# A change to a kernel

A Trainium2 kernel in raw Bass. Each change is traced through the code before it is run; then its result is given, and at the end why.

## The inputs

From the reference program:

~~~python
kernel_name = 'mk_macaron_d1_jaxref_r8_ae8249'
_drawn_inputs = setup_inputs
def setup_inputs(seed: int=0):
    np.random.seed(seed)
    _w = jnp.asarray
    def _L0_attn_setup():
        import jax, jax.numpy as jnp
        import numpy as np
        B, L, H, U = (4, 512, 128, 128)
        key = jax.random.key(seed)
        k0, k1, k2, k3 = jax.random.split(key, 4)
        inputs = jax.random.normal(k0, (B, L, H), dtype=jnp.float32)
        W_rkv = jax.random.normal(k1, (H, 3 * U), dtype=jnp.float32) / np.sqrt(H)
        b_rkv = jnp.zeros((3 * U,), dtype=jnp.float32)
        W_o = jax.random.normal(k2, (U, H), dtype=jnp.float32) / np.sqrt(U)
        b_o = jnp.zeros((H,), dtype=jnp.float32)
        r_min, r_max = (0.9, 0.999)
        u = jax.random.uniform(k3, (U,), dtype=jnp.float32)
        nu_log = jnp.log(-0.5 * jnp.log(u * (r_max ** 2 - r_min ** 2) + r_min ** 2))
        gamma_log = jnp.zeros((U,), dtype=jnp.float32)
        return {'inputs': inputs, 'W_rkv': W_rkv, 'b_rkv': b_rkv, 'W_o': W_o, 'b_o': b_o, 'nu_log': nu_log, 'gamma_log': gamma_log}
    _L0_attn_in = _L0_attn_setup()
    def _L0_ffn_setup():
        import jax, jax.numpy as jnp
        import numpy as np
        EPS = 1e-06
        N_EXPERTS = 8
        def _rms_norm(x, scale, eps=EPS):
            mean_sq = jnp.mean(x.astype(jnp.float32) ** 2, axis=-1, keepdims=True)
            s = scale.astype(jnp.float32) * jax.lax.rsqrt(mean_sq + eps)
            return x * s.astype(x.dtype)
        def _dist2(x, y):
            nx = jnp.sum(x ** 2, axis=-1)[..., :, None]
            ny = jnp.sum(y ** 2, axis=-1)[..., None, :]
            return nx + ny - 2.0 * (x @ y.T)
        key = jax.random.key(seed)
        ks = jax.random.split(key, 5)
        dim, hidden, E = (128, 256, N_EXPERTS)
        x = jax.random.normal(ks[0], (4, 256, dim), dtype=jnp.float32)
        scale = jnp.ones((dim,), dtype=jnp.float32)
        centroids = jax.random.normal(ks[1], (E, dim), dtype=jnp.float32)
        up_w = jax.random.normal(ks[2], (E, dim, hidden * 2), dtype=jnp.float32) * dim ** (-0.5)
        down_w = jax.random.normal(ks[3], (E, hidden, dim), dtype=jnp.float32) * hidden ** (-0.5)
        return {'x': x, 'scale': scale, 'centroids': centroids, 'up_w': up_w, 'down_w': down_w}
    _L0_ffn_in = _L0_ffn_setup()
    _d = {'L0_attn_inputs': _L0_attn_in['inputs'], 'L0_attn_W_rkv': _L0_attn_in['W_rkv'], 'L0_attn_b_rkv': _L0_attn_in['b_rkv'], 'L0_attn_W_o': _L0_attn_in['W_o'], 'L0_attn_b_o': _L0_attn_in['b_o'], 'L0_attn_nu_log': _L0_attn_in['nu_log'], 'L0_attn_gamma_log': _L0_attn_in['gamma_log'], 'L0_ffn_scale': _L0_ffn_in['scale'], 'L0_ffn_centroids': _L0_ffn_in['centroids'], 'L0_ffn_up_w': _L0_ffn_in['up_w'], 'L0_ffn_down_w': _L0_ffn_in['down_w']}
    _x0 = _d['L0_attn_inputs']
    _d['L0_attn_inputs'] = jax.random.normal(jax.random.fold_in(jax.random.key(seed), 1), (8, 512, 128), dtype=_x0.dtype)
    del _x0
    return _d
def setup_inputs(seed=0):
    import zlib
    import numpy as np
    out = dict(_drawn_inputs(seed))
    spreads = {'L0_attn_b_rkv': (0.0, 0.1),
     'L0_attn_b_o': (0.0, 0.1),
     'L0_attn_gamma_log': (0.0, 2.0),
     'L0_ffn_scale': (1.0, 0.2)}
    factors = {}
    for name, (base, spread) in spreads.items():
        noise = np.random.default_rng([zlib.crc32(name.encode()), seed]).standard_normal(out[name].shape)
        drawn = base * np.exp(spread * noise) if base else spread * noise
        out[name] = jnp.asarray(drawn.astype(out[name].dtype))
    for name, factor in factors.items():
        out[name] = (out[name] * factor).astype(out[name].dtype)
    return out
~~~

## The kernel

This version passes the check below. Parts that the changes do not touch are left out, as marked.

~~~python
import concourse.bass as bass
import numpy as np
from concourse import mybir
from contextlib import ExitStack
F32 = mybir.dt.float32
F32R = mybir.dt.float32r
BF16 = mybir.dt.bfloat16
I32 = mybir.dt.int32
ALU = mybir.AluOpType
ACT = mybir.ActivationFunctionType
AX = mybir.AxisListType
P = 128
B, L, D = 8, 512, 128
E, HID = 8, 256
TOKENS = B * L
TILES = TOKENS // P
BT = L // P
SLOT_TILES = TILES + E - 1
FFNS = 2
LN_EPS, RMS_EPS, DEN_EPS = 1e-5, 1e-6, 1e-6
GATHER_BUFS = 6
XT_BUFS = 3
HT_BUFS = 3
HID_BUFS = 3
OUT_GROUP = 3
OUT_BUFS = 2 * OUT_GROUP
OUT_GROUPS = SLOT_TILES // OUT_GROUP
X_GROUPS = 2
X_TILES = TILES // X_GROUPS
DEPTH = 4
class Counter:
    def __init__(self, engine, sem):
        self.engine, self.sem, self.n = engine, sem, 0
    def mark(self, instruction):
        instruction.then_inc(self.sem, 1)
        self.n += 1
        return self.n
    def after(self, n):
        self.engine.wait_ge(self.sem, n)
def macaron(nc, x_in, w_rkv, b_rkv, w_o, b_o, nu_log, gamma_log, ffn_scale, centroids, up_w, down_w, out):
    xn_dram = [nc.dram_tensor(f"xn_scratch_{f}", (TOKENS, D), F32, kind="Internal").ap() for f in range(FFNS)]
    y_dram = [nc.dram_tensor(f"y_scratch_{f}", (SLOT_TILES * P, D), F32, kind="Internal").ap() for f in range(FFNS)]
# ... lines 43 to 46 left out
    with ExitStack() as ctx:
        def sb(name, shape, dt=F32):
            return ctx.enter_context(nc.sbuf_tensor(name, shape, dt))
        def pb(name):
            return ctx.enter_context(nc.psum_tensor(name, [P, 512], F32))
        def sem(name):
            return ctx.enter_context(nc.semaphore(name))
        x = sb("x", [P, TILES, D])
        xn = sb("xn", [P, TILES, D])
        up_raw = sb("up_raw", [P, E, 2 * HID])
        down_raw = sb("down_raw", [P, E, 2, D])
        up_hi = sb("up_hi", [P, E * 2 * HID], F32R)
        up_lo = sb("up_lo", [P, E * 2 * HID], F32R)
        down_half = sb("down_half", [P, E * 2 * D])
        wrkv = sb("wrkv", [D, 3 * P])
        wo = sb("wo", [P, D])
        den_eps = sb("den_eps", [P, 1])
        bo_row = sb("bo_row", [1, BT, D])
        cent = sb("cent", [E, D])
        cent_t = sb("cent_t", [D, E])
        cent_sq = sb("cent_sq", [D, E])
        cent_rhs = sb("cent_rhs", [D, E])
        cnorm = sb("cnorm", [P, E])
        cols = sb("cols", [P, 8])
        nu_c, gam_c, scale_c, br_c, bk_c, bv_c = (cols[:, i:i + 1] for i in range(6))
        lam = sb("lam", [P, 1])
        gamma = sb("gamma", [P, 1])
        neg_br = sb("neg_br", [P, 1])
        col_tmp = sb("col_tmp", [P, 2])
        lam_row = sb("lam_row", [P, L])
        ident = sb("ident", [P, P])
        ones_f = sb("ones_f", [P, TILES * E])
        ones_b = sb("ones_b", [P, P], BF16)
        before = sb("before", [P, P], BF16)
# ... lines 81 to 90 left out
        rows = [row_stats(f"rows{i}", 2, BT) for i in range(2)]
# ... lines 92 to 120 left out
        xt_hi = sb("xt_hi", [P, XT_BUFS, P], F32R)
        xt_lo = sb("xt_lo", [P, XT_BUFS, P], F32R)
        silu = sb("silu", [P, 2, HID])
        hid = sb("hid", [P, HID_BUFS, HID])
        ht = sb("ht", [P, HT_BUFS, 2 * P])
        y_out = sb("y_out", [P, OUT_BUFS, D])
        xa = sb("xa", [P, 2, BT, D])
        xa_t = sb("xa_t", [D, 2, L])
        ex_r = sb("ex_r", [P, L])
        ex_r1 = sb("ex_r1", [P, 2, L])
        ex_k = sb("ex_k", [P, 2, L])
        gk = sb("gk", [P, 2, L])
        kv = sb("kv", [P, L])
        u_kv = sb("u_kv", [P, L])
        u_k = sb("u_k", [P, 2, L])
        num = sb("num", [P, 2, L])
        den = sb("den", [P, L])
        den_r = sb("den_r", [P, 2, L])
        inv = sb("inv", [P, 2, L])
        gate_t = sb("gate_t", [P, 2, L])
        tr = [pb(f"tr{i}") for i in range(2)]
        up_ps = [pb(f"up_ps{i}") for i in range(2)]
        ht_ps = [pb(f"ht_ps{i}") for i in range(2)]
        y_ps = [pb(f"y_ps{i}") for i in range(2)]
        score_ps, rank_ps = y_ps
        r_ps, k_ps, v_ps, att_ps = up_ps[0], up_ps[1], (ht_ps[0], rank_ps), ht_ps[1]
        x_loaded = [sem(f"x_loaded{b}") for b in range(B)]
        cols_loaded = sem("cols_loaded")
        attw_loaded = sem("attw_loaded")
        up_loaded = sem("up_loaded")
        down_loaded = sem("down_loaded")
        const_made = sem("const_made")
        cent_made = sem("cent_made")
        pe_setup = sem("pe_setup")
        act_setup = sem("act_setup")
        dve_setup = sem("dve_setup")
# ... lines 157 to 203 left out
        @block.sync
        def _(sp):
            for b in range(B):
                sp.dma_start(x[:, BT * b:BT * (b + 1), :], x_tiles[:, BT * b:BT * (b + 1), :]).then_inc(x_loaded[b], 16)
            sp.dma_start(up_raw[:, :, :], up_w.rearrange("e d h -> d e h")).then_inc(up_loaded, 16)
            sp.dma_start(down_raw[:, :, :, :], down_w.rearrange("e (c p) d -> p e c d", p=P)).then_inc(down_loaded, 16)
            sp.dma_start(wrkv[:, :], w_rkv).then_inc(attw_loaded, 16)
            sp.dma_start(wo[:, :], w_o).then_inc(attw_loaded, 16)
            for t in range(BT):
                sp.dma_start(bo_row[:, t, :], b_o.rearrange("(a d) -> a d", a=1)).then_inc(attw_loaded, 16)
            for f in range(FFNS):
                for b in range(B):
                    sp.wait_ge(xn_ready, B * f + b + 1)
                    if f == 0:
                        sp.wait_ge(xn_act_ready, b + 1)
                    sp.dma_start(xn_tiles[f][:, BT * b:BT * (b + 1), :],
                                 xn[:, BT * b:BT * (b + 1), :]).then_inc(xn_stored, 16)
                for g in range(OUT_GROUPS):
                    sp.wait_ge(y_ready, SLOT_TILES * f + OUT_GROUP * (g + 1))
                    s = OUT_GROUP * (g % 2)
                    sp.dma_start(y_tiles[f][:, OUT_GROUP * g:OUT_GROUP * (g + 1), :],
                                 y_out[:, s:s + OUT_GROUP, :]).then_inc(y_stored[g % 2], 16)
            for b in range(B):
                sp.wait_ge(y_gathered[b], 2 * 16 * BT)
                sp.dma_start(out_tiles[:, BT * b:BT * (b + 1), :],
                             x[:, BT * b:BT * (b + 1), :]).then_inc(out_stored, 16)
            sp.wait_ge(out_stored, 16 * B)
        @block.gpsimd
        def _(pool):
# ... lines 233 to 249 left out
            pool.tensor_tensor(up_lo[:, :], up_raw[:, :, :].rearrange("p e h -> p (e h)"),
                               up_hi[:, :].bitcast(F32), ALU.subtract).then_inc(up_lo_ready, 1)
            def gather_y(f, t):
                if t % BT == 0:
                    pool.wait_ge(base_ready, B * f + t // BT + 1)
                pool.indirect_dma_start(x[:, t, :], None, y_dram[f],
                                        bass.IndirectOffsetOnAxis(ap=pos_i[:, t:t + 1], axis=0),
                                        compute_op=ALU.add).then_inc(y_gathered[t // BT], 16)
            def denominator(b):
                pool.wait_ge(u_k_ready, b + 1)
                pool.wait_ge(ex_ready, b + 1)
                step.after(step.mark(pool.tensor_tensor(den[:, :], u_k[:, b % 2, :], gk[:, b % 2, :], ALU.add)))
                if b >= 2:
                    pool.wait_ge(inv_ready, b - 1)
                pool.tensor_tensor(den_r[:, b % 2, :], den[:, :], ex_r1[:, b % 2, :], ALU.mult).then_inc(den_ready, 1)
            def gated(b):
                pool.wait_ge(inv_ready, b + 1)
                if b >= 2:
                    pool.wait_ge(att_done, b - 1)
                pool.tensor_tensor(gate_t[:, b % 2, :], num[:, b % 2, :], inv[:, b % 2, :], ALU.mult).then_inc(gate_ready, 1)
            for f in range(FFNS):
                pool.wait_ge(route_ready, f + 1)
# ... lines 272 to 300 left out
        def _(act):
            step = Counter(act, act_step)
            act.dma_start(cent[:, :], centroids).then_inc(cols_loaded, 16)
            for src, dst in ((ffn_scale, scale_c), (nu_log, nu_c), (gamma_log, gam_c),
                             (b_rkv[0:P], br_c), (b_rkv[P:2 * P], bk_c), (b_rkv[2 * P:3 * P], bv_c)):
                act.dma_start(dst, src.rearrange("(p a) -> p a", a=1)).then_inc(cols_loaded, 16)
            act.wait_ge(cols_loaded, 16 * 7)
            act.preload_act_table_set("natural_log_exp_and_others")
            a = step.mark(nc.scalar.activation(col_tmp[:, 0:1], nu_c, ACT.Exp))
            nc.scalar.activation(col_tmp[:, 1:2], nu_c, ACT.Exp, bias=gam_c).then_inc(act_setup, 1)
            step.after(a)
            nc.scalar.activation(lam[:, :], col_tmp[:, 0:1], ACT.Exp, scale=-1.0).then_inc(act_setup, 1)
            nc.scalar.mul(neg_br[:, :], br_c, -1.0).then_inc(act_setup, 1)
            act.wait_ge(cent_made, 1)
            nc.scalar.activation(cent_sq[:, :], cent_t[:, :], ACT.Square).then_inc(act_setup, 1)
            def transposed_copy(f, b):
                n = B * f + b
                act.wait_ge(xn_transposed, n + 1)
                if n >= 2:
                    act.wait_ge(scored, n - 1)
                nc.scalar.copy(xn_t[:, n % 2, :], (tr[1] if f else tr[n % 2])[:, :]).then_inc(xn_t_ready, 1)
            def base(f, b):
                act.wait_ge(xn_ready, B * f + b + 1)
                for t in range(BT * b, BT * (b + 1)):
                    last = nc.scalar.activation(x[:, t, :], x[:, t, :], ACT.Identity,
                                                bias=base_b[:, t:t + 1], scale=base_s[:, t:t + 1])
                last.then_inc(base_ready, 1)
# ... lines 328 to 331 left out
            def experts(f):
                def x_hi(j):
                    n = SLOT_TILES * f + j
                    act.wait_ge(xt_transposed, n + 1)
                    if n >= XT_BUFS:
                        act.wait_ge(up_done, n - XT_BUFS + 1)
                    nc.scalar.activation(xt_hi[:, n % XT_BUFS, :], tr[n % 2][:, 0:P], ACT.Copy,
                                         scale=scale_c).then_inc(xt_hi_ready, 1)
                def gate(j):
                    n = SLOT_TILES * f + j
                    act.wait_ge(up_done, n + 1)
                    if n >= 2:
                        act.wait_ge(hid_ready, n - 1)
                    nc.scalar.activation(silu[:, n % 2, :], up_ps[n % 2][:, HID:2 * HID], ACT.Silu).then_inc(silu_ready, 1)
                def h_copy(j):
                    n = SLOT_TILES * f + j
                    act.wait_ge(ht_transposed, n + 1)
                    if n >= HT_BUFS:
                        act.wait_ge(down_done, n - HT_BUFS + 1)
                    nc.scalar.copy(ht[:, n % HT_BUFS, :], ht_ps[n % 2][:, 0:2 * P]).then_inc(ht_ready, 1)
                x_hi(0)
                x_hi(1)
                for j in range(SLOT_TILES + 2):
                    if j < SLOT_TILES:
                        gate(j)
                    if j + 2 < SLOT_TILES:
                        x_hi(j + 2)
                    if j >= 2:
                        h_copy(j - 2)
            for g in range(X_GROUPS):
                seed(g, first_rows[g])
                act.wait_ge(rows_ready, g + 1)
                r = first_rows[g]
                for i in range(1, X_TILES, 2):
                    t = X_TILES * g + i
                    last = nc.scalar.activation(xn[:, t, :], x[:, t, :], ACT.Identity,
                                                bias=r["bias"][:, 1, i:i + 1], scale=r["val"][:, 1, i:i + 1])
                    if t % BT == BT - 1:
                        last.then_inc(xn_act_ready, 1)
            for b in range(B):
                transposed_copy(0, b)
            act.wait_ge(up_loaded, 16)
            nc.scalar.copy(up_hi[:, :], up_raw[:, :, :].rearrange("p e h -> p (e h)")).then_inc(up_hi_ready, 1)
            act.wait_ge(down_loaded, 16)
            nc.scalar.mul(down_half[:, :], down_raw[:, :, :, :].rearrange("p e c d -> p (e c d)"), 0.5).then_inc(down_ready, 1)
            for b in range(B):
                base(0, b)
            act.preload_act_table_set("silu_and_others")
            experts(0)
            act.preload_act_table_set("natural_log_exp_and_others")
            def keys(b):
                act.wait_ge(rkv_done, b + 1)
                if b >= 2:
                    act.wait_ge(kv_ready, b - 1)
                    act.wait_ge(u_k_ready, b - 1)
                    act.wait_ge(den_ready, b - 1)
                a = step.mark(nc.scalar.activation(ex_k[:, b % 2, :], k_ps[:, :], ACT.Exp, bias=bk_c))
                c = step.mark(nc.scalar.activation(ex_r[:, :], r_ps[:, :], ACT.Exp, bias=neg_br[:, :], scale=-1.0))
                step.after(a)
                nc.scalar.activation(gk[:, b % 2, :], ex_k[:, b % 2, :], ACT.Identity, bias=den_eps[:, :], scale=gamma[:, :])
                step.after(c)
                nc.scalar.activation(ex_r1[:, b % 2, :], ex_r[:, :], ACT.Identity, bias=1.0).then_inc(ex_ready, 1)
            def normalise(i):
                r = rows[i % 2]
                act.wait_ge(rows_ready, X_GROUPS + i + 1)
                if i < B:
                    if i >= 2:
# ... lines 399 to 409 left out
            for i in range(B + DEPTH):
# ... lines 411 to 414 left out
                if i < B:
                    act.wait_ge(xa_transposed, i + 1)
                    if i >= 2:
                        act.wait_ge(rkv_done, i - 1)
                    nc.scalar.copy(xa_t[:, i % 2, :], tr[0][:, :]).then_inc(xa_t_ready, 1)
                if i >= DEPTH:
                    transposed_copy(1, i - DEPTH)
# ... lines 422 to 426 left out
        def _(dve):
            step = Counter(dve, dve_step)
            v = nc.vector
            def row_moments(r, k, i, t):
                return v.bn_stats(r["stats"][:, k, i, :], x[:, t, :])
            def rows_1(r, after):
                s = r["stats"]
                step.after(after)
                step.mark(v.tensor_tensor(r["mean"][:, :, :], s[:, :, :, 1], s[:, :, :, 4], ALU.add))
                step.mark(v.tensor_tensor(r["diff"][:, :, :], s[:, :, :, 1], s[:, :, :, 4], ALU.subtract))
                return step.mark(v.tensor_tensor(r["var"][:, :, :], s[:, :, :, 2], s[:, :, :, 5], ALU.add))
            def rows_2(r, after):
                step.after(after)
                step.mark(v.tensor_scalar(r["mean"][:, :, :], r["mean"][:, :, :], 0.5, None, ALU.mult))
                return step.mark(v.scalar_tensor_tensor(r["diff"][:, :, :], r["diff"][:, :, :], 0.25, r["diff"][:, :, :],
                                                        ALU.mult, ALU.mult))
            def rows_3(r, after):
                step.after(after)
                return step.mark(v.scalar_tensor_tensor(r["var"][:, :, :], r["var"][:, :, :], 1.0 / D, r["diff"][:, :, :],
                                                        ALU.mult, ALU.add))
            def rows_4(r, after):
                step.after(after)
                return step.mark(v.tensor_scalar(r["arg"][:, 0:r["kinds"], :], r["var"][:, :, :], LN_EPS, None, ALU.add))
            def rows_5(r, after):
                k = r["kinds"]
                step.after(after)
                v.scalar_tensor_tensor(r["arg"][:, k, :], r["arg"][:, k - 1, :], RMS_EPS, r["var"][:, k - 1, :],
                                       ALU.mult, ALU.add).then_inc(args_ready, 1)
            def rows_6(n, r):
                dve.wait_ge(seed_ready, n + 1)
                return step.mark(v.tensor_tensor(r["tmp"][:, :, :], r["val"][:, :, :], r["val"][:, :, :], ALU.mult))
            def rows_7(r, after):
                step.after(after)
                return step.mark(v.scalar_tensor_tensor(r["tmp"][:, :, :], r["tmp"][:, :, :], -0.5, r["arg"][:, :, :],
                                                        ALU.mult, ALU.mult))
            def rows_8(r, after):
                step.after(after)
                return step.mark(v.scalar_tensor_tensor(r["val"][:, :, :], r["tmp"][:, :, :], 1.5, r["val"][:, :, :],
                                                        ALU.add, ALU.mult))
# ... lines 466 to 477 left out
            def route(f):
                by_token = "p e t -> p t e"
                dve.wait_ge(scored, B * (f + 1))
                step.after(step.mark(v.tensor_tensor(
                    score[:, :, :].rearrange(by_token), score_ps[:, 0:TILES * E].rearrange("p (t e) -> p t e", e=E),
                    cnorm[:, :].unsqueeze(1).to_broadcast([P, TILES, E]), ALU.subtract)))
                step.after(step.mark(v.tensor_reduce(best[:, :], score[:, :, :].rearrange(by_token), axis=AX.X, op=ALU.max)))
                wide = best[:, :].unsqueeze(1).to_broadcast([P, E, TILES])
                step.after(step.mark(v.tensor_tensor(code[:, :, :], score[:, :, :], wide, ALU.is_ge)))
                step.after(step.mark(v.tensor_tensor(code[:, :, :], code[:, :, :], rank_code[:, :, :], ALU.mult)))
                step.after(step.mark(v.tensor_reduce(best[:, :], code[:, :, :].rearrange(by_token), axis=AX.X, op=ALU.max)))
                v.tensor_tensor(onehot[:, :, :], code[:, :, :], wide, ALU.is_equal).then_inc(onehot_ready, 1)
                dve.wait_ge(ranks_ready, f + 1)
                total = rank_ps[:, TILES * E:2 * TILES * E]
                csum2 = csum[:, :, :].rearrange("p e t -> p (e t)")
                slot2 = slot[:, :, :].rearrange("p e t -> p (e t)")
                step.after(step.mark(v.tensor_tensor_scan(csum2, ones_f[:, :], total, 0.0, ALU.mult, ALU.add)))
                step.mark(v.tensor_copy(starts[:, 1:E + 1], csum[:, :, TILES - 1]))
                step.after(step.mark(v.tensor_tensor(slot2, csum2, total, ALU.subtract)))
                step.mark(v.tensor_tensor(slot2, slot2, rank_ps[:, 0:TILES * E], ALU.add))
                step.after(step.mark(v.tensor_tensor(count[:, :], starts[:, 1:E + 1], starts[:, 0:E], ALU.subtract)))
                step.after(step.mark(v.tensor_scalar(tiles_i[:, :], count[:, :], float(P - 1), None, ALU.add)))
                step.after(step.mark(v.tensor_scalar(tiles_i[:, :], tiles_i[:, :], 7, None, ALU.arith_shift_right)))
                step.after(step.mark(v.tensor_copy(tiles_f[:, :], tiles_i[:, :])))
                step.after(step.mark(v.tensor_tensor_scan(tile_end[:, :], ones_f[:, 0:E], tiles_f[:, :], 0.0,
                                                          ALU.mult, ALU.add)))
                step.after(step.mark(v.tensor_tensor(pad[:, :], tile_end[:, :], tiles_f[:, :], ALU.subtract)))
                step.after(step.mark(v.scalar_tensor_tensor(pad[:, :], pad[:, :], float(P), starts[:, 0:E],
                                                            ALU.mult, ALU.subtract)))
                step.after(step.mark(v.tensor_tensor(slot[:, :, :], slot[:, :, :],
                                                     pad[:, :].unsqueeze(2).to_broadcast([P, E, TILES]), ALU.add)))
                step.after(step.mark(v.tensor_tensor(slot2, slot2, onehot[:, :, :].rearrange("p e t -> p (e t)"), ALU.mult)))
                step.after(step.mark(v.tensor_reduce(pos[:, :], slot[:, :, :].rearrange(by_token), axis=AX.X, op=ALU.add)))
                step.after(step.mark(v.tensor_copy(pos_i[:, :], pos[:, :])))
                step.mark(v.tensor_scalar(hi_i[:, :], pos_i[:, :], 7, None, ALU.arith_shift_right))
                step.after(step.mark(v.tensor_scalar(lo_i[:, :], pos_i[:, :], P - 1, None, ALU.bitwise_and)))
                step.mark(v.tensor_copy(hi_f[:, :], hi_i[:, :]))
                step.after(step.mark(v.tensor_copy(lo_f[:, :], lo_i[:, :])))
                step.after(step.mark(v.tensor_tensor(
                    in_tile[:, :, :], iota_tile[:, :].unsqueeze(1).to_broadcast([P, TILES, SLOT_TILES]),
                    hi_f[:, :].unsqueeze(2).to_broadcast([P, TILES, SLOT_TILES]), ALU.is_equal)))
                step.mark(v.tensor_tensor(tok_id[:, :, 0, :], in_tile[:, :, :], iota_tok_tile[:, :, :], ALU.mult))
                step.after(step.mark(v.tensor_scalar(tok_id[:, :, 1, :], in_tile[:, :, :], iota_part[:, :], None, ALU.mult)))
                for t in range(TILES):
                    v.tensor_scalar(in_slot[:, t, :], iota_slot[:, :], lo_f[:, t:t + 1], None,
                                    ALU.is_equal).then_inc(in_slot_ready, 1)
                step.after(step.mark(v.tensor_tensor(
                    past[:, :, :], iota_tile[0:1, :].unsqueeze(2).to_broadcast([1, SLOT_TILES, E]),
                    tile_end[0:1, :].unsqueeze(1).to_broadcast([1, SLOT_TILES, E]), ALU.is_ge)))
                step.after(step.mark(v.tensor_reduce(exp_f[:, :], past[:, :, :], axis=AX.X, op=ALU.add)))
                step.after(step.mark(v.tensor_scalar(exp_i[:, :], exp_f[:, :], float(E - 1), None, ALU.min)))
                dve.wait_ge(src_summed, f + 1)
                v.tensor_copy(src_tok[:, :], tr[0][:, 0:SLOT_TILES]).then_inc(route_ready, 1)
            def experts(f):
                def x_lo(j):
                    n = SLOT_TILES * f + j
                    dve.wait_ge(xt_hi_ready, n + 1)
                    v.scalar_tensor_tensor(xt_lo[:, n % XT_BUFS, :], tr[n % 2][:, 0:P], scale_c,
                                           xt_hi[:, n % XT_BUFS, :].bitcast(F32), ALU.mult, ALU.subtract
                                           ).then_inc(xt_lo_ready, 1)
                def hidden(j):
                    n = SLOT_TILES * f + j
                    dve.wait_ge(silu_ready, n + 1)
                    if n >= HID_BUFS:
                        dve.wait_ge(ht_transposed, n - HID_BUFS + 1)
                    v.tensor_tensor(hid[:, n % HID_BUFS, :], up_ps[n % 2][:, 0:HID], silu[:, n % 2, :], ALU.mult).then_inc(hid_ready, 1)
                def y_copy(j):
                    n = SLOT_TILES * f + j
                    dve.wait_ge(down_done, n + 1)
                    g = j // OUT_GROUP
                    if j % OUT_GROUP == 0 and OUT_GROUPS * f + g >= 2:
                        per = [sum(1 for k in range(OUT_GROUPS) if k % 2 == s) for s in range(2)]
                        dve.wait_ge(y_stored[g % 2], 16 * (per[g % 2] * f + g // 2))
                    s = OUT_GROUP * (g % 2) + j % OUT_GROUP
                    v.tensor_copy(y_out[:, s, :], y_ps[n % 2][:, 0:D]).then_inc(y_ready, 1)
                x_lo(0)
                x_lo(1)
                for j in range(SLOT_TILES + 3):
                    if j < SLOT_TILES:
                        hidden(j)
                    if j + 2 < SLOT_TILES:
                        x_lo(j + 2)
                    if j >= 3:
                        y_copy(j - 3)
            dve.wait_ge(pe_setup, 1)
            v.tensor_copy(cent_t[:, :], tr[0][:, 0:E]).then_inc(cent_made, 1)
            dve.wait_ge(cent_made, 1)
            dve.wait_ge(cols_loaded, 16 * 7)
            v.tensor_scalar(cent_rhs[:, :], cent_t[:, :], scale_c, 2.0, ALU.mult, ALU.mult).then_inc(dve_setup, 1)
            step.mark(v.memset(starts[:, 0:1], 0.0))
            dve.wait_ge(act_setup, 3)
            step.mark(v.tensor_scalar(gamma[:, :], col_tmp[:, 1:2], -1.0, None, ALU.add))
            dve.wait_ge(const_made, 3)
            step.mark(v.tensor_scalar(lam_row[:, 0:TILES * E], ones_f[:, :], lam[:, :], None, ALU.mult))
            step.mark(v.tensor_scalar(lam_row[:, TILES * E:L], ones_f[:, 0:L - TILES * E], lam[:, :], None, ALU.mult))
            dve.wait_ge(pe_setup, 2)
            step.mark(v.tensor_copy(cnorm[:, :], tr[1][:, 0:E]))
            v.memset(den_eps[:, :], DEN_EPS).then_inc(dve_setup, 1)
            for r in rows:
                last = v.memset(r["stats"][:, :, :, :], 1.0)
            step.mark(last)
            def first_moments(g, i):
                t = X_TILES * g + i
                if t % BT == 0:
                    dve.wait_ge(x_loaded[t // BT], 16)
                return row_moments(first_rows[g], 0, i, t)
            def first_rest(g, after, between):
                r = first_rows[g]
                a = rows_1(r, after)
                between(3)
                a = rows_2(r, a)
                between(3)
                a = rows_3(r, a)
                between(2)
                a = rows_4(r, a)
                between(2)
                rows_5(r, a)
                between(6)
                a = rows_6(g, r)
                a = rows_7(r, a)
                a = rows_8(r, a)
                rows_9(r, X_TILES * g, a)
                dve.wait_ge(rows_ready, g + 1)
                for i in range(0, X_TILES, 2):
                    t = X_TILES * g + i
                    last = v.tensor_scalar(xn[:, t, :], x[:, t, :], r["val"][:, 1, i:i + 1], r["bias"][:, 1, i:i + 1],
                                           ALU.mult, ALU.add)
                    if t % BT == BT - 2:
                        last.then_inc(xn_ready, 1)
            for i in range(X_TILES):
                last = first_moments(0, i)
            done = step.mark(last)
            second = []
            def second_moments(n):
                for _ in range(n):
                    second.append(step.mark(first_moments(1, len(second))))
            first_rest(0, done, second_moments)
            first_rest(1, second[-1], lambda n: None)
            dve.wait_ge(const_made, 10)
            route(0)
            experts(0)
            xv = x[:, :, :].rearrange("p t d -> p (t d)")
            moments_done = 0
            for i in range(B + DEPTH):
                r = rows[i % 2]
                s = i - 2 if 2 <= i < B + 2 else None
                o = i - 3 if 3 <= i < B + 3 else None
                if i < B:
                    dve.wait_ge(y_gathered[i], 16 * BT)
                    for t in range(BT):
                        last = row_moments(r, 0, t, BT * i + t)
                    moments_done = step.mark(last)
                if s is not None:
                    k = ex_k[:, s % 2, :]
                    dve.wait_ge(ex_ready, s + 1)
                    v.scalar_tensor_tensor(kv[:, :], v_ps[s % 2][:, :], bv_c, k, ALU.add, ALU.mult).then_inc(kv_ready, 1)
                a = rows_1(r, moments_done)
                if s is not None:
                    if s >= 2:
                        dve.wait_ge(den_ready, s - 1)
                    v.tensor_tensor_scan(u_k[:, s % 2, :], lam_row[:, :], k, 0.0, ALU.mult, ALU.add).then_inc(u_k_ready, 1)
                a = rows_2(r, a)
                if s is not None:
                    dve.wait_ge(kv_ready, s + 1)
                    scanned = step.mark(v.tensor_tensor_scan(u_kv[:, :], lam_row[:, :], kv[:, :], 0.0, ALU.mult, ALU.add))
                a = rows_3(r, a)
                a = rows_4(r, a)
                if s is not None:
                    step.after(scanned)
                    if s >= 2:
                        dve.wait_ge(gate_ready, s - 1)
                    numed = step.mark(v.scalar_tensor_tensor(num[:, s % 2, :], kv[:, :], gamma[:, :], u_kv[:, :],
                                                             ALU.mult, ALU.add))
                rows_5(r, a)
                if o is not None:
                    xb = xv[:, L * o:L * (o + 1)]
                    dve.wait_ge(att_done, o + 1)
                    dve.wait_ge(xa_ready, o + 1)
                    v.tensor_tensor(xb, xb, att_ps[:, :], ALU.add).then_inc(x2_ready, 1)
                a = rows_6(X_GROUPS + i, r)
                if o is not None:
                    nxt = rows[(i + 1) % 2]
                    dve.wait_ge(x2_ready, o + 1)
                    for t in range(BT):
                        last = row_moments(nxt, 1, t, BT * o + t)
# ... lines 663 to 665 left out
                if s is not None:
                    dve.wait_ge(den_ready, s + 1)
                rows_9(r, BT * (i - DEPTH) if i >= DEPTH else None, a)
                if s is not None:
                    v.reciprocal(inv[:, s % 2, :], den_r[:, s % 2, :]).then_inc(inv_ready, 1)
            route(1)
            experts(1)
        @block.tensor
        def _(pe):
            mm = nc.tensor.matmul
            pe.wait_ge(const_made, 4)
            pe.wait_ge(cols_loaded, 16 * 7)
            nc.tensor.transpose(tr[0][:, 0:E], cent[:, :], ident[0:E, 0:E]).then_inc(pe_setup, 1)
            pe.wait_ge(act_setup, 4)
            mm(tr[1][:, 0:E], ones_f[:, 0:P], cent_sq[:, :], start=True, stop=True).then_inc(pe_setup, 1)
            def xn_transpose(f, b):
                n = B * f + b
                pe.wait_ge(xn_ready, n + 1)
                if f == 0:
                    pe.wait_ge(xn_act_ready, b + 1)
                if f:
                    pe.wait_ge(xn_t_ready, n)
                elif n >= 2:
                    pe.wait_ge(xn_t_ready, n - 1)
                for t in range(BT):
                    last = nc.tensor.transpose((tr[1] if f else tr[n % 2])[:, t * P:(t + 1) * P], xn[:, BT * b + t, :], ident[:, :])
                last.then_inc(xn_transposed, 1)
            def score_batch(f, b):
                n = B * f + b
                pe.wait_ge(xn_t_ready, n + 1)
                for t in range(BT):
                    k = BT * b + t
                    last = mm(score_ps[:, k * E:(k + 1) * E], xn_t[:, n % 2, t * P:(t + 1) * P], cent_rhs[:, :],
                              start=True, stop=True)
                last.then_inc(scored, 1)
            def ranks(f):
                hot = onehot[:, :, :].rearrange("p e t -> p (e t)")
                pe.wait_ge(onehot_ready, f + 1)
                mm(rank_ps[:, 0:TILES * E], before[:, :], hot, start=True, stop=True)
                mm(rank_ps[:, TILES * E:2 * TILES * E], ones_b[:, :], hot, start=True, stop=True).then_inc(ranks_ready, 1)
                for t in range(TILES):
                    pe.wait_ge(in_slot_ready, TILES * f + t + 1)
                    for part in range(2):
                        last = mm(tr[0][:, 0:SLOT_TILES], in_slot[:, t, :], tok_id[:, t, part, :],
                                  start=t + part == 0, stop=t + part == TILES)
                last.then_inc(src_summed, 1)
            def load_expert(j):
                return nc.values_load(exp_i[0:1, j:j + 1], engines=(mybir.EngineType.PE,), min_val=0, max_val=E - 1,
                                      skip_runtime_bounds_check_because="a count of experts, cut at the last one")
            def experts(f):
                expert = {}
                def x_t(j):
                    n = SLOT_TILES * f + j
                    pe.wait_ge(tile_gathered[n % GATHER_BUFS], 16 * (n // GATHER_BUFS + 1))
                    if n >= 2:
                        pe.wait_ge(xt_lo_ready, n - 1)
                    nc.tensor.transpose(tr[n % 2][:, 0:P], gathered[:, n % GATHER_BUFS, :], ident[:, :]).then_inc(xt_transposed, 1)
                def up(j):
                    n = SLOT_TILES * f + j
                    pe.wait_ge(xt_lo_ready, n + 1)
                    if n >= 2:
                        pe.wait_ge(hid_ready, n - 1)
                    h, lo = (z[:, n % XT_BUFS, :] for z in (xt_hi, xt_lo))
                    at = bass.ds(expert[j] * (2 * HID), 2 * HID)
                    mm(up_ps[n % 2][:, :], h, up_hi[:, at], start=True, stop=False)
                    mm(up_ps[n % 2][:, :], h, up_lo[:, at], start=False, stop=False)
                    mm(up_ps[n % 2][:, :], lo, up_hi[:, at], start=False, stop=True).then_inc(up_done, 1)
                def h_t(j):
                    n = SLOT_TILES * f + j
                    pe.wait_ge(hid_ready, n + 1)
                    if n >= 2:
                        pe.wait_ge(ht_ready, n - 1)
                    for c in range(2):
                        last = nc.tensor.transpose(ht_ps[n % 2][:, c * P:(c + 1) * P], hid[:, n % HID_BUFS, c * P:(c + 1) * P],
                                                   ident[:, :])
                    last.then_inc(ht_transposed, 1)
                def down(j):
                    n = SLOT_TILES * f + j
                    pe.wait_ge(ht_ready, n + 1)
                    if n >= 2:
                        pe.wait_ge(y_ready, n - 1)
                    for c in range(2):
                        at = bass.ds(expert[j] * (2 * D) + c * D, D)
                        last = mm(y_ps[n % 2][:, 0:D], ht[:, n % HT_BUFS, c * P:(c + 1) * P], down_half[:, at],
                                  start=c == 0, stop=c == 1)
                    last.then_inc(down_done, 1)
                pe.wait_ge(route_ready, f + 1)
                for j in range(SLOT_TILES):
                    expert[j] = load_expert(j)
                x_t(0)
                x_t(1)
                pe.wait_ge(up_lo_ready, 1)
                pe.wait_ge(down_ready, 1)
                for j in range(SLOT_TILES + 3):
                    if j < SLOT_TILES:
                        up(j)
                    if j >= 3:
                        down(j - 3)
                    if j + 2 < SLOT_TILES:
                        x_t(j + 2)
                    if 0 <= j - 2 < SLOT_TILES:
                        h_t(j - 2)
            pe.wait_ge(dve_setup, 1)
            for b in range(B):
                xn_transpose(0, b)
                if b >= 1:
                    score_batch(0, b - 1)
            score_batch(0, B - 1)
            ranks(0)
            experts(0)
            def project(b):
                pe.wait_ge(xa_ready, b + 1)
                if b >= 1:
                    pe.wait_ge(xa_t_ready, b)
                for t in range(BT):
                    last = nc.tensor.transpose(tr[0][:, t * P:(t + 1) * P], xa[:, b % 2, t, :], ident[:, :])
                last.then_inc(xa_transposed, 1)
                pe.wait_ge(xa_t_ready, b + 1)
                if b >= 1:
                    pe.wait_ge(ex_ready, b)
                if b >= 2:
                    pe.wait_ge(kv_ready, b - 1)
                for i, bank in enumerate((r_ps, k_ps, v_ps[b % 2])):
                    last = mm(bank[:, :], wrkv[:, i * P:(i + 1) * P], xa_t[:, b % 2, :], start=True, stop=True)
                last.then_inc(rkv_done, 1)
            def att_out(b):
                pe.wait_ge(gate_ready, b + 1)
                if b >= 1:
                    pe.wait_ge(x2_ready, b)
                for t in range(BT):
                    o = att_ps[:, t * D:(t + 1) * D]
                    mm(o, ones_f[0:1, 0:P], bo_row[0:1, t, :], start=True, stop=False)
                    last = mm(o, gate_t[:, b % 2, t * P:(t + 1) * P], wo[:, :], start=False, stop=True)
                last.then_inc(att_done, 1)
            pe.wait_ge(attw_loaded, 16 * (2 + BT))
            for i in range(B + DEPTH):
                if 3 <= i < B + 3:
                    att_out(i - 3)
                if i < B:
                    project(i)
                if i >= DEPTH:
                    xn_transpose(1, i - DEPTH)
                    score_batch(1, i - DEPTH)
            ranks(1)
            experts(1)
_INS = ['L0_attn_inputs', 'L0_attn_W_rkv', 'L0_attn_b_rkv', 'L0_attn_W_o', 'L0_attn_b_o', 'L0_attn_nu_log',
        'L0_attn_gamma_log', 'L0_ffn_scale', 'L0_ffn_centroids', 'L0_ffn_up_w', 'L0_ffn_down_w']
def kernel(**inputs):
# ... lines 814 to 817 left out
    for name in _INS:
        a = np.ascontiguousarray(inputs[name])
        arrays[f"in_{name}"] = a
        args.append(nc.dram_tensor(f"in_{name}", a.shape, mybir.dt.from_np(a.dtype), kind="ExternalInput").ap())
    out = nc.dram_tensor("out", (B, L, D), F32, kind="ExternalOutput").ap()
# ... lines 823 to 826 left out
~~~

## The check

Each version is built for the chip and then run in the instruction-level simulator with its race detector on. The run must end, and the outputs must be finite and agree with the reference within bounds. A version can fail by a data race, a semaphore race, a deadlock, NaN or inf, wrong values, a read of memory that it has not written, or a refusal by the build. The simulator fills memory that was never written with NaN and refuses most reads of bytes that still belong to an earlier tile. The race detector takes semaphore waits and drains, with what follows from them, as order. Queue order serves between TensorE's matmuls and transposes, except in the row-tile case below; on another engine it does not order a compute instruction's write after an earlier compute instruction's read, whatever the distance. It also counts as data races, when nothing orders them, two engines on one PSUM bank and 32-partition quadrant, reads included; two matmuls from different row tiles of one tiling mode into one bank and quadrant; and two Pool instructions in which different Q7 cores both read or both write the same 16 partitions, the cores being counted from each operand's start partition. A wait on an engine's compute instruction covers its earlier compute instructions. Most reads of SBUF or PSUM bytes last written under another tensor's name are refused, padding included.

## Change 1, to the kernel above

~~~diff
--- before.py
+++ after.py
@@ -25,9 +25,9 @@
 OUT_GROUP = 3
 OUT_BUFS = 2 * OUT_GROUP
 OUT_GROUPS = SLOT_TILES // OUT_GROUP
-X_GROUPS = 2
+X_GROUPS = 4
 X_TILES = TILES // X_GROUPS
-DEPTH = 4
+DEPTH = 5
 class Counter:
     def __init__(self, engine, sem):
         self.engine, self.sem, self.n = engine, sem, 0
@@ -61,7 +61,10 @@
         wrkv = sb("wrkv", [D, 3 * P])
         wo = sb("wo", [P, D])
         den_eps = sb("den_eps", [P, 1])
-        bo_row = sb("bo_row", [1, BT, D])
+        bo_row = sb("bo_row", [1, BT * D])
+        bo_hi = sb("bo_hi", [1, BT * D], F32R)
+        bo_lo = sb("bo_lo", [1, BT * D], F32R)
+        ones_r = sb("ones_r", [1, P], F32R)
         cent = sb("cent", [E, D])
         cent_t = sb("cent_t", [D, E])
         cent_sq = sb("cent_sq", [D, E])
@@ -127,12 +130,12 @@
         xa = sb("xa", [P, 2, BT, D])
         xa_t = sb("xa_t", [D, 2, L])
         ex_r = sb("ex_r", [P, L])
-        ex_r1 = sb("ex_r1", [P, 2, L])
-        ex_k = sb("ex_k", [P, 2, L])
-        gk = sb("gk", [P, 2, L])
+        ex_r1 = up_raw[:, 0:2, :]
+        ex_k = up_raw[:, 2:4, :]
+        gk = up_raw[:, 4:6, :]
         kv = sb("kv", [P, L])
         u_kv = sb("u_kv", [P, L])
-        u_k = sb("u_k", [P, 2, L])
+        u_k = up_raw[:, 6:8, :]
         num = sb("num", [P, 2, L])
         den = sb("den", [P, L])
         den_r = sb("den_r", [P, 2, L])
@@ -210,7 +213,7 @@
             sp.dma_start(wrkv[:, :], w_rkv).then_inc(attw_loaded, 16)
             sp.dma_start(wo[:, :], w_o).then_inc(attw_loaded, 16)
             for t in range(BT):
-                sp.dma_start(bo_row[:, t, :], b_o.rearrange("(a d) -> a d", a=1)).then_inc(attw_loaded, 16)
+                sp.dma_start(bo_row[:, t * D:(t + 1) * D], b_o.rearrange("(a d) -> a d", a=1)).then_inc(attw_loaded, 16)
             for f in range(FFNS):
                 for b in range(B):
                     sp.wait_ge(xn_ready, B * f + b + 1)
@@ -311,8 +314,6 @@
             step.after(a)
             nc.scalar.activation(lam[:, :], col_tmp[:, 0:1], ACT.Exp, scale=-1.0).then_inc(act_setup, 1)
             nc.scalar.mul(neg_br[:, :], br_c, -1.0).then_inc(act_setup, 1)
-            act.wait_ge(cent_made, 1)
-            nc.scalar.activation(cent_sq[:, :], cent_t[:, :], ACT.Square).then_inc(act_setup, 1)
             def transposed_copy(f, b):
                 n = B * f + b
                 act.wait_ge(xn_transposed, n + 1)
@@ -368,17 +369,23 @@
                                                 bias=r["bias"][:, 1, i:i + 1], scale=r["val"][:, 1, i:i + 1])
                     if t % BT == BT - 1:
                         last.then_inc(xn_act_ready, 1)
-            for b in range(B):
+                if g == 0:
+                    act.wait_ge(cent_made, 1)
+                    nc.scalar.activation(cent_sq[:, :], cent_t[:, :], ACT.Square).then_inc(act_setup, 1)
+                for b in range(X_TILES // BT * (g - 1), X_TILES // BT * g):
+                    if b >= 0:
+                        transposed_copy(0, b)
+            for b in range(B - X_TILES // BT, B):
                 transposed_copy(0, b)
             act.wait_ge(up_loaded, 16)
             nc.scalar.copy(up_hi[:, :], up_raw[:, :, :].rearrange("p e h -> p (e h)")).then_inc(up_hi_ready, 1)
             act.wait_ge(down_loaded, 16)
             nc.scalar.mul(down_half[:, :], down_raw[:, :, :, :].rearrange("p e c d -> p (e c d)"), 0.5).then_inc(down_ready, 1)
-            for b in range(B):
-                base(0, b)
             act.preload_act_table_set("silu_and_others")
             experts(0)
             act.preload_act_table_set("natural_log_exp_and_others")
+            for b in range(B):
+                base(0, b)
             def keys(b):
                 act.wait_ge(rkv_done, b + 1)
                 if b >= 2:
@@ -559,23 +566,18 @@
                         x_lo(j + 2)
                     if j >= 3:
                         y_copy(j - 3)
-            dve.wait_ge(pe_setup, 1)
-            v.tensor_copy(cent_t[:, :], tr[0][:, 0:E]).then_inc(cent_made, 1)
-            dve.wait_ge(cent_made, 1)
-            dve.wait_ge(cols_loaded, 16 * 7)
-            v.tensor_scalar(cent_rhs[:, :], cent_t[:, :], scale_c, 2.0, ALU.mult, ALU.mult).then_inc(dve_setup, 1)
-            step.mark(v.memset(starts[:, 0:1], 0.0))
-            dve.wait_ge(act_setup, 3)
-            step.mark(v.tensor_scalar(gamma[:, :], col_tmp[:, 1:2], -1.0, None, ALU.add))
-            dve.wait_ge(const_made, 3)
-            step.mark(v.tensor_scalar(lam_row[:, 0:TILES * E], ones_f[:, :], lam[:, :], None, ALU.mult))
-            step.mark(v.tensor_scalar(lam_row[:, TILES * E:L], ones_f[:, 0:L - TILES * E], lam[:, :], None, ALU.mult))
-            dve.wait_ge(pe_setup, 2)
-            step.mark(v.tensor_copy(cnorm[:, :], tr[1][:, 0:E]))
-            v.memset(den_eps[:, :], DEN_EPS).then_inc(dve_setup, 1)
-            for r in rows:
-                last = v.memset(r["stats"][:, :, :, :], 1.0)
-            step.mark(last)
+            def set_up():
+                dve.wait_ge(pe_setup, 1)
+                v.tensor_copy(cent_t[:, :], rank_ps[:, 0:E]).then_inc(cent_made, 1)
+                dve.wait_ge(cent_made, 1)
+                dve.wait_ge(cols_loaded, 16 * 7)
+                v.tensor_scalar(cent_rhs[:, :], cent_t[:, :], scale_c, 2.0, ALU.mult, ALU.mult).then_inc(dve_setup, 1)
+                step.mark(v.memset(starts[:, 0:1], 0.0))
+                dve.wait_ge(act_setup, 3)
+                step.mark(v.tensor_scalar(gamma[:, :], col_tmp[:, 1:2], -1.0, None, ALU.add))
+                dve.wait_ge(const_made, 3)
+                step.mark(v.tensor_scalar(lam_row[:, 0:TILES * E], ones_f[:, :], lam[:, :], None, ALU.mult))
+                step.mark(v.tensor_scalar(lam_row[:, TILES * E:L], ones_f[:, 0:L - TILES * E], lam[:, :], None, ALU.mult))
             def first_moments(g, i):
                 t = X_TILES * g + i
                 if t % BT == 0:
@@ -584,15 +586,15 @@
             def first_rest(g, after, between):
                 r = first_rows[g]
                 a = rows_1(r, after)
+                between(2)
+                a = rows_2(r, a)
+                between(1)
+                a = rows_3(r, a)
+                between(1)
+                a = rows_4(r, a)
+                between(1)
+                rows_5(r, a)
                 between(3)
-                a = rows_2(r, a)
-                between(3)
-                a = rows_3(r, a)
-                between(2)
-                a = rows_4(r, a)
-                between(2)
-                rows_5(r, a)
-                between(6)
                 a = rows_6(g, r)
                 a = rows_7(r, a)
                 a = rows_8(r, a)
@@ -604,24 +606,40 @@
                                            ALU.mult, ALU.add)
                     if t % BT == BT - 2:
                         last.then_inc(xn_ready, 1)
+            for r in rows:
+                last = v.memset(r["stats"][:, :, :, :], 1.0)
+            step.mark(last)
+            v.memset(den_eps[:, :], DEN_EPS).then_inc(dve_setup, 1)
+            done = 0
             for i in range(X_TILES):
-                last = first_moments(0, i)
-            done = step.mark(last)
-            second = []
-            def second_moments(n):
-                for _ in range(n):
-                    second.append(step.mark(first_moments(1, len(second))))
-            first_rest(0, done, second_moments)
-            first_rest(1, second[-1], lambda n: None)
+                done = step.mark(first_moments(0, i))
+            for g in range(X_GROUPS):
+                ahead = []
+                def next_moments(n):
+                    if g + 1 < X_GROUPS:
+                        for _ in range(n):
+                            ahead.append(step.mark(first_moments(g + 1, len(ahead))))
+                first_rest(g, done, next_moments)
+                if g == 0:
+                    set_up()
+                if ahead:
+                    done = ahead[-1]
             dve.wait_ge(const_made, 10)
+            dve.wait_ge(pe_setup, 2)
+            step.after(step.mark(v.tensor_copy(cnorm[:, :], rank_ps[:, E:2 * E])))
             route(0)
             experts(0)
+            dve.wait_ge(attw_loaded, 16 * (2 + BT))
+            step.mark(v.tensor_copy(ones_r[:, :], ones_f[0:1, 0:P]))
+            part = step.mark(v.tensor_copy(bo_hi[:, :], bo_row[:, :]))
+            step.after(part)
+            v.tensor_tensor(bo_lo[:, :], bo_row[:, :], bo_hi[:, :].bitcast(F32), ALU.subtract).then_inc(dve_setup, 1)
             xv = x[:, :, :].rearrange("p t d -> p (t d)")
             moments_done = 0
             for i in range(B + DEPTH):
                 r = rows[i % 2]
                 s = i - 2 if 2 <= i < B + 2 else None
-                o = i - 3 if 3 <= i < B + 3 else None
+                o = i - 4 if 4 <= i < B + 4 else None
                 if i < B:
                     dve.wait_ge(y_gathered[i], 16 * BT)
                     for t in range(BT):
@@ -675,9 +693,7 @@
             mm = nc.tensor.matmul
             pe.wait_ge(const_made, 4)
             pe.wait_ge(cols_loaded, 16 * 7)
-            nc.tensor.transpose(tr[0][:, 0:E], cent[:, :], ident[0:E, 0:E]).then_inc(pe_setup, 1)
-            pe.wait_ge(act_setup, 4)
-            mm(tr[1][:, 0:E], ones_f[:, 0:P], cent_sq[:, :], start=True, stop=True).then_inc(pe_setup, 1)
+            nc.tensor.transpose(rank_ps[:, 0:E], cent[:, :], ident[0:E, 0:E]).then_inc(pe_setup, 1)
             def xn_transpose(f, b):
                 n = B * f + b
                 pe.wait_ge(xn_ready, n + 1)
@@ -730,6 +746,8 @@
                     mm(up_ps[n % 2][:, :], h, up_hi[:, at], start=True, stop=False)
                     mm(up_ps[n % 2][:, :], h, up_lo[:, at], start=False, stop=False)
                     mm(up_ps[n % 2][:, :], lo, up_hi[:, at], start=False, stop=True).then_inc(up_done, 1)
+                    if j + 2 < SLOT_TILES:
+                        expert[j + 2] = load_expert(j + 2)
                 def h_t(j):
                     n = SLOT_TILES * f + j
                     pe.wait_ge(hid_ready, n + 1)
@@ -750,7 +768,7 @@
                                   start=c == 0, stop=c == 1)
                     last.then_inc(down_done, 1)
                 pe.wait_ge(route_ready, f + 1)
-                for j in range(SLOT_TILES):
+                for j in range(2):
                     expert[j] = load_expert(j)
                 x_t(0)
                 x_t(1)
@@ -765,21 +783,25 @@
                         x_t(j + 2)
                     if 0 <= j - 2 < SLOT_TILES:
                         h_t(j - 2)
-            pe.wait_ge(dve_setup, 1)
             for b in range(B):
                 xn_transpose(0, b)
+                if b == 1:
+                    pe.wait_ge(dve_setup, 2)
+                    pe.wait_ge(act_setup, 4)
+                    mm(rank_ps[:, E:2 * E], ones_f[:, 0:P], cent_sq[:, :], start=True, stop=True).then_inc(pe_setup, 1)
                 if b >= 1:
                     score_batch(0, b - 1)
             score_batch(0, B - 1)
             ranks(0)
             experts(0)
-            def project(b):
+            def xa_transpose(b):
                 pe.wait_ge(xa_ready, b + 1)
                 if b >= 1:
                     pe.wait_ge(xa_t_ready, b)
                 for t in range(BT):
                     last = nc.tensor.transpose(tr[0][:, t * P:(t + 1) * P], xa[:, b % 2, t, :], ident[:, :])
                 last.then_inc(xa_transposed, 1)
+            def project(b):
                 pe.wait_ge(xa_t_ready, b + 1)
                 if b >= 1:
                     pe.wait_ge(ex_ready, b)
@@ -792,13 +814,16 @@
                 pe.wait_ge(gate_ready, b + 1)
                 if b >= 1:
                     pe.wait_ge(x2_ready, b)
+                mm(att_ps[:, :], ones_r[:, :], bo_hi[:, :], start=True, stop=False)
+                mm(att_ps[:, :], ones_r[:, :], bo_lo[:, :], start=False, stop=False)
                 for t in range(BT):
-                    o = att_ps[:, t * D:(t + 1) * D]
-                    mm(o, ones_f[0:1, 0:P], bo_row[0:1, t, :], start=True, stop=False)
-                    last = mm(o, gate_t[:, b % 2, t * P:(t + 1) * P], wo[:, :], start=False, stop=True)
+                    last = mm(att_ps[:, t * D:(t + 1) * D], gate_t[:, b % 2, t * P:(t + 1) * P], wo[:, :], start=False, stop=t == BT - 1)
                 last.then_inc(att_done, 1)
             pe.wait_ge(attw_loaded, 16 * (2 + BT))
+            pe.wait_ge(dve_setup, 3)
             for i in range(B + DEPTH):
+                if i < B:
+                    xa_transpose(i)
                 if 3 <= i < B + 3:
                     att_out(i - 3)
                 if i < B:
~~~

### Trace

1. Hunks in order.
 - `X_GROUPS` 2→4, so `X_TILES` is 8; `DEPTH` 4→5.
 - `bo_row` becomes [1,512]; `bo_hi`, `bo_lo` and `ones_r` are added as F32R on one partition.
 - `ex_r1`, `ex_k`, `gk` and `u_k` become slices of `up_raw`.
 - The SP bias loads are re-indexed.
 - ACT: `cent_sq` moves behind group 0, transposed copies enter the group loop, `base(0,b)` moves behind `experts(0)`.
 - DVE: `set_up` runs after group 0; `den_eps` now comes first; the `between` counts change; `cnorm` is read just before `route(0)`; the bias is split; `o = i - 4`.
 - PE: the centroid work moves from `tr` to `rank_ps`; expert loads become rolling; `xa_transpose` is split from `project`; `att_out` starts one group over the bank.

2. Group counts. Do the pieces cover eight tiles? `between` gives 2+1+1+1+3 = 8, so `ahead` holds moments 0..7 of group g+1, and `done = ahead[-1]` covers them. Group 3 adds none. g=0 covers t 0..7, g=3 covers t 24..31. DVE increments `xn_ready` at t=2,6,…, eight times in all; ACT increments at t=3,7,…, also eight. `first_rows` and `row_stats` are left out; the printed indices fit four sets of eight tiles.

3. Does the start deadlock? DVE runs moments 0 and `first_rest(0)`, which needs `seed(0)`. ACT reaches it after `act_setup` 3, with no wait on `cent_made` before it any more. After the odd tiles of group 0, ACT waits `cent_made` 1. DVE reaches `set_up` after its even tiles; it waits `pe_setup` 1, which PE posts after `const_made` 4 and the column loads, and `act_setup` 3, which is already posted. So `cent_made` arrives and ACT makes `cent_sq` as `act_setup` 4.

4. PE start. b=0: transposes into `tr[0]`. b=1: `tr[1]`, then waits `dve_setup` 2 and `act_setup` 4, the norm matmul, then `score_batch(0,0)` waiting `xn_t_ready` 1. ACT gives that at g=1, range(0,2). At g=2, copy 2 waits `xn_transposed` 3 and `scored` 1; PE's transpose 2 needs `xn_act_ready` 3 (posted at g=1) and `xn_t_ready` 1. Copy 3 waits `scored` 2, which PE issues after transpose 2. The last range is 6..7 after the loop. No cycle is met. At g=0 the range is -2..-1, skipped by `if b >= 0`.

5. `dve_setup` numbering. den_eps is 1, cent_rhs 2, bo_lo 3, all on DVE in queue order. PE's wait moved from 1 to 2 before the first score, so `cent_rhs` is covered. `gamma` and `lam_row` now follow increment 2; ACT's `keys` reads `gamma` far later, after `rows_ready` counts posted behind `set_up`. The printed ACT code holds no `dve_setup` wait ahead of the group loop; `seed` is left out.

6. `rank_ps` as setup bank. The transpose writes columns 0..7, and DVE reads them before `cent_rhs`. The norm matmul into columns 8..15 follows `dve_setup` 2, so that read is finished. DVE's `cnorm` copy waits `pe_setup` 2. PE's next write there is `ranks(0)`, behind `onehot_ready` 1, which follows the copy. In between PE writes `score_ps`, another bank. The copy is marked and waited before `route`, which closes it.

7. Aliases in `up_raw`. Each is [P,2,512], as before, under one tensor name. Could they overwrite weights still being read? Readers are ACT's `up_hi` copy and Pool's `up_lo` subtraction. PE waits `up_lo_ready` in `experts(0)`; ACT's `keys` waits `rkv_done`, posted by PE afterwards; DVE's `u_k` write follows `ex_ready`. The subtraction itself reads `up_hi`, so it follows ACT's copy; its wait is among the omitted lines. `experts(1)` reads only `up_hi`, `up_lo`, not `up_raw`. Reuse waits within `keys` and the scan are unchanged. SBUF use falls by 16 KiB for about 4.5 KiB added.

8. `base(0,b)` after `experts(0)`. It overwrites `x` in place. Earlier ACT reads of odd tiles are covered through `xn_act_ready` → PE → `xn_transposed`, waited by ACT's copies; DVE's reads through `xn_ready`. Pool's `gather_y` waits `base_ready`; its place among Pool's expert gathers is left out, but it needs the stored y rows, which need `experts(0)` anyway.

9. Bias operands. DVE writes `ones_r`, then `bo_hi`, waits `part`, which covers both, then subtracts into `bo_lo`. `attw_loaded` 16*6 covers all six loads. PE waits `dve_setup` 3. Matmul shapes: [1,128] by [1,512] into 512 fp32 columns, one bank, both operands F32R. F32R writes by DVE occur in `xt_lo` too.

10. `att_out` bits. The first matmul clears the bank and sets all 512 columns in all four quadrants; `bo_lo` adds; four `wo` matmuls each add on 128 columns with `start=False`. Every sum is bias plus product. Is the late `stop` only on t=3 harmful? The Trainium skill's PSUM page says that `last_mm` acts as flag 0 and has no observable effect. DVE reads after `att_done`, on the last matmul. The K=1 tile starts at row 0 like the K=128 ones, so no second row-tile position arises.

11. Rolling expert loads. j=0,1 are loaded first; `expert[2]` after `up(0)`; `expert[38]` after `up(36)`. `down(j-3)` uses an older entry. `exp_i` is rewritten by `route(1)` only after `scored` 16, behind all loads on PE. Its first read follows `route_ready`.

12. Pipeline depth. At DVE i=4, o=0: x2, then moments into `rows[1]`, consumed at i=5 with tile base `BT*(i-DEPTH)` = 0. Last: o=7 at i=11, consumed at i=12, the final trip of 13. Stats of kind 1 start as 1.0, so no NaN.

13. Deadlock in the middle, i=6. PE: `xa_transpose(6)` needs DVE trip 6 and `normalise(6)`; trip 6 needs `att_done` 3, from `att_out(2)` at PE trip 5, and `ex_ready` 5 from keys 4, after project 4. Then `att_out(3)` waits `gate_ready` 4 (inv from DVE trip 5) and `x2_ready` 3 (o=2, trip 6). The split order closes: no wait points forward. `gated(4)` waits `att_done` 3, also posted earlier. The ACT trip's order is partly left out; keys must precede the next norm as before.

14. Buffers at the greater depth: `inv` writing s comes after `gate_ready` s-1, so gated(s-2) has read. `gate_t` waits `att_done`. `att_ps` waits `x2_ready` b. `tr[0]` waits `xa_t_ready` b before reuse; `tr[1]` waits `xn_t_ready` n.

15. Weighing: no printed line yields a fault. The riskiest new access is ACT and DVE writing into `up_raw`, closed by `pe.wait_ge(up_lo_ready, 1)` ahead of `rkv_done`. Remaining doubt sits in the omitted `seed`, `normalise` and Pool loop, and in the lone closing `stop`. The forecast is a pass.

Verdict before the run: it passes the check (chance of passing: 82 in 100).

### Result

The version passed the check.

## Why change 1 passed

A near version deadlocked:

~~~text
DeadlockException: Deadlock detected!
simulate(): machine quiescent with 33 timeline(s) still parked — deadlock:
  core 0 I-1935: parked on SemWait { wait: SyncWait { sync_type: semaphore, id: 123, ant_name: Some("seed_ready"), wait_mode: sem_ge_imm, wait_value: Some(1), wait_reg: None }, receive_overhead_ns: 7 }
  core 0 I-193: parked on SemWait { wait: SyncWait { sync_type: semaphore, id: 117, ant_name: Some("up_hi_ready"), wait_mode: sem_ge_imm, wait_value: Some(1), wait_reg: None }, receive_overhead_ns: 35 }
[cut]
~~~

From that version to this one (the hunks that bear on the fault; 5 others are left out):

~~~diff
--- before.py
+++ after.py
@@ -315,6 +315,4 @@
             nc.scalar.activation(lam[:, :], col_tmp[:, 0:1], ACT.Exp, scale=-1.0).then_inc(act_setup, 1)
             nc.scalar.mul(neg_br[:, :], br_c, -1.0).then_inc(act_setup, 1)
-            act.wait_ge(cent_made, 1)
-            nc.scalar.activation(cent_sq[:, :], cent_t[:, :], ACT.Square).then_inc(act_setup, 1)
             def transposed_copy(f, b):
                 n = B * f + b
@@ -372,4 +370,7 @@
                     if t % BT == BT - 1:
                         last.then_inc(xn_act_ready, 1)
+                if g == 0:
+                    act.wait_ge(cent_made, 1)
+                    nc.scalar.activation(cent_sq[:, :], cent_t[:, :], ACT.Square).then_inc(act_setup, 1)
                 for b in range(X_TILES // BT * (g - 1), X_TILES // BT * g):
                     if b >= 0:
~~~

The easiest place to break is the setup order on ScalarE. DVE now calls `set_up()` only after `first_rest(0)`, and `first_rest(0)` runs `rows_6`, which waits for `seed_ready` 1 from ACT's `seed(0, ...)`. Anything ACT waits for ahead of that seed must therefore not come from `set_up`.

In the near version `act.wait_ge(cent_made, 1)` stood before the group loop, while `cent_made` is incremented inside `set_up`. ACT waited for DVE, and DVE waited for ACT's seed. The message shows I-1935 parked on `seed_ready` 1. I-193, parked on `up_hi_ready` 1, is likely Pool's wait for ACT's later copy, a consequence of the same stall. The message shown is cut before ACT's own wait, so that link is read from the code.

In this version the wait and `cent_sq` sit under `if g == 0:`, after the seed and odd tiles of group 0, so the seed goes out first. In the kernel before the change, DVE wrote `cent_t` before any group, which protected the early wait.

The deciding rule comes from the code: each engine's stream is in order, so a wait ahead of an increment that its own producer needs closes a cycle. The same cycle on a chip is not run.

The trace in hindsight. Step 3 decided it: it follows `cent_made` to `set_up`, notes that ACT reaches `seed(0)` "with no wait on `cent_made` before it any more", and so closes exactly the near version's cycle. The counts recompute: 2+1+1+1+3 = 8 moments, `dve_setup` 1 to 3, the last consumption at i=12, and `expert[38]` after `up(36)`.

Steps 2, 5, 7, 8 and 13 lean partly on left-out lines. Step 15 ranks the `up_raw` aliases as riskiest; the near version's failure was in the setup order instead. The pass settles, for the simulator, the doubts about the aliases, the lone closing `stop` and the omitted waits.

To carry over. When a setup block is moved behind a pipelined phase on one engine, list every increment it posts, and check that no other engine waits for one of them ahead of the work that phase itself needs.
